# A change to a kernel

A Trainium2 kernel in raw Bass. Each change is traced through the code before it is run; then its result is given, and at the end why.

## The inputs

From the reference program:

~~~python
kernel_name = 'mk_macaron_d1_jaxref_r8_e3f896'
~~~

The reference program's inputs, by name, type and shape:

~~~text
L0_attn_x: float32 [1, 2048, 128]
L0_attn_wq: float32 [128, 128]
L0_attn_bq: float32 [128]
L0_attn_wk: float32 [128, 128]
L0_attn_bk: float32 [128]
L0_attn_wv: float32 [128, 128]
L0_attn_bv: float32 [128]
L0_attn_wo: float32 [128, 128]
L0_attn_bo: float32 [128]
L0_ffn_W_fc: float32 [512, 128]
L0_ffn_ln_w: float32 [512]
L0_ffn_ln_b: float32 [512]
L0_ffn_W_proj: float32 [128, 512]
~~~

## The kernel

This version passes the check below. Parts that the changes do not touch are left out, as marked.

~~~python
from contextlib import ExitStack
import numpy as np
import concourse.bass as bass
from concourse import mybir
F32 = mybir.dt.float32
BF16 = mybir.dt.bfloat16
ALU = mybir.AluOpType
ACT = mybir.ActivationFunctionType
AX = mybir.AxisListType
P = 128
S = 2048
D = 128
H = 512
NH = 16
HD = D // NH
NT = S // P
CT = 4
NC = NT // CT
CS = CT * P
KH = H // P
LN_EPS = 1e-5
ABS_EPS = 1e-6
Q_PART = (0, 1, 0, 1, 2, 0)
K_PART = (0, 1, 1, 0, 0, 2)
HR = 64
R_QK = len(Q_PART) * HD
R_ALL = R_QK + 3
PAIRS = NH // 2
SCALE = float(1.0 / np.sqrt(np.float32(HD)))
TURNS = 2 * PAIRS // 2
VW = 2 * HD
VCOLS = NH * VW + 32 - VW
A_STEP = 2 * CT * 2
B_STEP = 2 * NT
BATCH = 4
NB = B_STEP // BATCH
LEAD = 25
PRING = 16
NG = NC * PAIRS
UNITS = NG * A_STEP
CUT_AT = 2
SUM_AT = 3
REC_AT = 8
OUT_AT = 4
ROW_DMAS = 4
OD_DMAS = 8
LATE = {(NG - 2, 5): ("O", 0), (NG - 2, 6): ("O", 1), (NG - 2, 7): ("O", 2),
        (NG - 1, 1): ("F", 0), (NG - 1, 3): ("F", 1), (NG - 1, 5): ("F", 2)}
QSTEPS = 12
K_CUT = (9, 12)
WARM = 10
SETUP_V = 9
W_DMAS = 11
C_TILE = CT
C_TWO = 2
C_EXP = 3
C_ONE = 1
C_RING = PRING // BATCH
def rope_tables():
    inv = (1.0 / 10000.0 ** (np.arange(0, HD, 2, dtype=np.float32) / np.float32(HD))).astype(np.float32)
    ang = (np.arange(S, dtype=np.float32)[:, None] * inv[None, :]).astype(np.float32).astype(np.float64)
    cos = np.concatenate([np.cos(ang), np.cos(ang)], 1)
    sin = np.concatenate([-np.sin(ang), np.sin(ang)], 1)
    both = np.stack([cos, sin], 0).astype(np.float32)
    return np.ascontiguousarray(both.reshape(2, NT, P, HD).transpose(2, 0, 1, 3))
def macaron(nc, x, wq, bq, wk, bk, wv, bv, wo, bo, w_fc, ln_w, ln_b, w_proj, out):
    rope_dram = nc.inline_tensor(rope_tables(), name="rope_tables").ap()
    sums = nc.dram_tensor("head_sums", [NG, P, CS], F32, kind="Internal").ap()
    with ExitStack() as ctx:
        def sb(name, shape, dt=F32):
            return ctx.enter_context(nc.sbuf_tensor(name, shape, dt))
        def sem(name):
            return ctx.enter_context(nc.semaphore(name))
        ps = ctx.enter_context(nc.psum_tensor("ps", [P, 8, 512], F32))
        psb = ps[:, :, :].bitcast(BF16)
        FC, TP = 0, 7
        PR = (6, 4)
        TR = (4, 5, 6)
        A0, EXP, PO = 0, (4, 5, 7), 6
        X = sb("X", [P, NT, D])
        X1 = sb("X1", [P, NT, D])
        X2 = sb("X2", [P, NT, D])
        Y = X1
        XB = sb("XB", [P, NT, D])
        ring = sb("ring", [P, PRING, CS])
# ... lines 86 to 88 left out
        XT = ring[:, 3 * KH - 1, :]
# ... lines 90 to 121 left out
        WT = sb("WT", [P, 4, D])
# ... lines 123 to 127 left out
        terms = sb("terms", [P, 2, CT, NH, HR], BF16)
        KT = sb("KT", [P, PAIRS, S], BF16)
        QT = sb("QT", [P, PAIRS, S], BF16)
        XF = QT[:, 0:2, :].rearrange("p j n -> p (j n)").bitcast(F32)
        OT = X[:, :, :].rearrange("p t d -> p (t d)")
        late_rows = terms[:, :, :, :, :].rearrange("p n t h r -> p (n t h r)").bitcast(F32)
        OD = late_rows[:, 0:4 * CS].rearrange("p (s n) -> p s n", s=4)
        xl = late_rows[:, 4 * CS:8 * CS].rearrange("p (c t d) -> p c t d", c=NC, t=CT)
        Vx = sb("Vx", [P, NT, VCOLS])
        mh = sb("mh", [P, 2, A_STEP])
        top = sb("top", [P, 2 * CT])
        cuts = sb("cuts", [P, 2, 2 * CT])
        zeros = sb("zeros", [P, 2 * CT])
        warm_in = sb("warm_in", [P, H], BF16)
        table = sb("table", [P, 2])
        mp = sb("mp", [P, 2, 32], BF16)
        mrow = sb("mrow", [P, 2, 32], BF16)
        outT = sb("outT", [P, 2, CS])
        wo_n = sb("wo_n", [P, D])
        x_in = sem("x_in")
        w_in = sem("w_in")
        wf_in = sem("wf_in")
        ident0 = sem("ident0")
        consts = sem("consts")
# ... lines 152 to 160 left out
        h_ready = sem("h_ready")
        sq_ready = sem("sq_ready")
# ... lines 163 to 166 left out
        x1_ready = sem("x1_ready")
# ... lines 168 to 177 left out
        m_in = [[sem(f"m_in{h}_{j}") for j in range(PAIRS)] for h in range(2)]
        a_ready = sem("a_ready")
        a_free = sem("a_free")
        b_ready = sem("b_ready")
        p_ready = sem("p_ready")
        pv_done = sem("pv_done")
        po_free = sem("po_free")
        m_step = sem("m_step")
        top_ready = sem("top_ready")
        mp_ready = sem("mp_ready")
        rows_ready = sem("rows_ready")
        o_out = [sem(f"o_out{x}") for x in range(2)]
        od_in = sem("od_in")
        od_sum = sem("od_sum")
        od_rec = sem("od_rec")
        ot_ready = sem("ot_ready")
        turned = sem("turned")
        taken = sem("taken")
        o_ready = sem("o_ready")
        y_ready = sem("y_ready")
        y_out = sem("y_out")
        block = ctx.enter_context(nc.Block())
        def row_slots(h, j, c, a):
            to = QT[HR * h + R_QK:HR * h + R_ALL, j, c * CS:(c + 1) * CS]
            return to.rearrange("r (q a n) -> r q a n", q=CT, a=4)[:, :, a, :]
        def late_tiles(bank):
            return ps[:, bank, :].rearrange("p (t d) -> p t d", t=CT)
        def o_tiles(c):
            return late_tiles(A0 + c if c < NC - 1 else FC)
        def f_tiles(c):
            return late_tiles((A0 + 3, A0, A0 + 1, FC + 1)[c])
        def chunk(t, c):
            return t[:, bass.ds(c * CT, CT), :]
        @block.sync
        def _(sp):
            sp.dma_start(wfc_n[:, :, :], w_fc.rearrange("(k p) d -> p k d", p=P)).then_inc(wf_in, 16)
            sp.dma_start(wpj_n[:, :], w_proj).then_inc(wf_in, 16)
            sp.dma_start(X[:, :, :], x.rearrange("a (t p) d -> p (a t) d", p=P)).then_inc(x_in, 16)
            def rows(g):
                j, c = g % PAIRS, g // PAIRS
                sp.wait_ge(rows_ready, g + 1)
                for a in range(4):
                    sp.dma_start(row_slots(0, j, c, a), mrow[32 * a:32 * a + 3 * CT, g % 2, :])\
                        .then_inc(m_in[0][j], 16)
            def sums_out(g):
                sp.wait_ge(po_free, g + C_ONE + 1)
                sp.dma_start(sums[g], outT[:, g % 2, :]).then_inc(o_out[g % 2], 16)
            def sums_in(c):
                for x in range(2):
                    sp.wait_ge(o_out[x], 16 * (c + 1) * PAIRS // 2)
                if c:
                    sp.wait_ge(ot_ready, c)
                for h in range(2):
                    for kind in range(2):
                        for par in range(2):
                            r = HR * h + 32 * par + HD * kind
                            sp.dma_start(OD[HR * h:HR * (h + 1), 2 * kind + par, :],
                                         sums[c * PAIRS:(c + 1) * PAIRS, r:r + HD, :]).then_inc(od_in, 16)
            rows(0)
            for g in range(NG):
                if g:
                    sums_out(g - 1)
                if g + 1 < NG:
                    rows(g + 1)
                if g and g % PAIRS == 0:
                    sums_in(g // PAIRS - 1)
            sums_out(NG - 1)
            sums_in(NC - 1)
            for c in range(NC):
                sp.wait_ge(y_ready, c + 1)
                sp.dma_start(out.rearrange("a (t p) d -> p (a t) d", p=P)[:, c * CT:(c + 1) * CT, :],
                             chunk(Y, c)).then_inc(y_out, 16)
            sp.wait_ge(y_out, 16 * NC)
        @block.gpsimd
        def _(pool):
# ... lines 253 to 261 left out
            g.memset(mp[:, :, :], 0.0).then_inc(ident0, 1)
            pool.wait_ge(ident0, 1)
            g.affine_select(out=ident[:, :], in_=ident[:, :], compare_op=ALU.not_equal, fill=1.0, base=0,
                            pattern=[[-1, P]], channel_multiplier=1)
# ... lines 266 to 272 left out
            g.memset(ones[:, :], 1.0).then_inc(consts, 1)
            pool.wait_ge(consts, 1)
            def ln_scale(which, c, b):
                n = c + NC * which + 1
                pool.wait_ge(ln_mv, n)
                t = slice(b * CT, (b + 1) * CT)
                g.tensor_tensor(ve[:, t], mv[:, t, 1], eps[:, :], ALU.add).then_inc(ln_ve, 1)
                pool.wait_ge(ln_ve, n)
                g.tensor_tensor(rs[:, t], ve[:, t], half_neg[:, :], ALU.pow).then_inc(ln_rs, 1)
            def residual(p, c):
                g.tensor_tensor(chunk(XB, c), chunk((X, X2)[p], c),
                                halfb[:, :].unsqueeze(1).broadcast_to([P, CT, D]), ALU.add).then_inc(xb_ready, 1)
            def hidden_scale(p, c):
                pool.wait_ge(h_var, c + p * NC + 1)
                g.tensor_tensor(rsh[:, :], var4[:, :], half_neg[:, :], ALU.pow).then_inc(h_rs, 1)
# ... lines 288 to 302 left out
            def project_chunk(c, more):
                if more:
                    ln_scale(1, c + 1, 0)
                pool.wait_ge(qk_ev, c * CT + 2 * CT)
                for n in range(2):
                    x4 = qk[:, n, :, :].rearrange("p t (h d) -> p t h d", d=HD)
                    s4 = qs[:, n, :, :].rearrange("p t (h d) -> p t h d", d=HD)
                    sin = rope[:, 1, bass.ds(c * CT, CT), :].unsqueeze(2)
                    half = HD // 2
                    g.tensor_tensor(s4[:, :, :, 0:half], x4[:, :, :, half:HD],
                                    sin[:, :, :, 0:half].broadcast_to([P, CT, NH, half]), ALU.mult)
                    g.tensor_tensor(s4[:, :, :, half:HD], x4[:, :, :, 0:half],
                                    sin[:, :, :, half:HD].broadcast_to([P, CT, NH, half]), ALU.mult)\
                        .then_inc(sin_ready, 1)
                g.tensor_tensor(chunk(X2, c), chunk(X1, c),
                                biasB[:, 3, :].unsqueeze(1).broadcast_to([P, CT, D]), ALU.add).then_inc(xb_ready, 1)
            with pool.Fori(0, NC - 1) as c:
                project_chunk(c, True)
            project_chunk(NC - 1, False)
            MSTEPS = 4
            def cut_max(i):
                done = [0]
                def step(ins):
                    done[0] += 1
                    ins.then_inc(m_step, 1)
                    pool.wait_ge(m_step, i * MSTEPS + done[0])
                def by_head(t):
                    return t.rearrange("p (h q) -> p h q", h=2)
                parts = mp[:, i % 2, 0:2 * 3 * CT].rearrange("p (h r q) -> p h r q", h=2, r=3)
                whole, zero = by_head(top[:, :]), by_head(zeros[:, :])
                left, rest = by_head(cuts[:, 0, :]), by_head(cuts[:, 1, :])
                pool.wait_ge(top_ready, i + 1)
                if i >= 2:
                    pool.wait_ge(rows_ready, i - 1)
                step(g.tensor_tensor(parts[:, :, 0, :], zero, whole, ALU.subtract))
                step(g.tensor_tensor(left, whole, parts[:, :, 0, :], ALU.add))
                step(g.tensor_tensor(parts[:, :, 1, :], zero, left, ALU.subtract))
                step(g.tensor_tensor(rest, left, parts[:, :, 1, :], ALU.add))
                g.tensor_tensor(parts[:, :, 2, :], zero, rest, ALU.subtract).then_inc(mp_ready, 1)
                assert done[0] == MSTEPS
            def rows(i):
                j, c = i % PAIRS, i // PAIRS
                pool.wait_ge(rows_ready, i + 1)
                for a in range(4):
                    g.dma_start(row_slots(1, j, c, a), mrow[32 * a + 3 * CT:32 * a + 6 * CT, i % 2, :])\
                        .then_inc(m_in[1][j], 16)
            def add_sums(c):
                pool.wait_ge(od_in, 16 * OD_DMAS * (c + 1))
                g.tensor_tensor(OD[:, 2, :], OD[:, 2, :], OD[:, 3, :], ALU.add).then_inc(od_sum, 1)
                g.tensor_tensor(OD[:, 0, :], OD[:, 0, :], OD[:, 1, :], ALU.add).then_inc(od_sum, 1)
            def divide(c):
                pool.wait_ge(od_sum, 2 * (c + 1))
                pool.wait_ge(od_rec, c + 1)
                g.tensor_tensor(OT[:, c * CS:(c + 1) * CS], OD[:, 0, :], OD[:, 3, :], ALU.mult).then_inc(ot_ready, 1)
            pool.wait_ge(t_ev, C_EXP + TURNS * NC)
            for i in range(NG):
                cut_max(i)
                rows(i)
                if i >= PAIRS and i % PAIRS == SUM_AT:
                    add_sums(i // PAIRS - 1)
                if i >= PAIRS and i % PAIRS == SUM_AT + 1:
                    divide(i // PAIRS - 1)
            for c in range(NC - 1):
                ln_scale(2, c, c)
                residual(1, c)
            hidden_scale(1, 0)
            add_sums(NC - 1)
            divide(NC - 1)
            hidden_scale(1, 1)
            ln_scale(2, NC - 1, NC - 1)
            residual(1, NC - 1)
            hidden_scale(1, 2)
            hidden_scale(1, 3)
        @block.vector
        def _(dve):
            v = nc.vector
            def rows_of(src, c, i):
                return src[:, bass.ds(c * CT + i, 1), :].rearrange("p t d -> p (t d)")
            def row_stats(src, c, b):
# ... lines 382 to 386 left out
                last.then_inc(ln_mv, 1)
            def norm_rows(which, src, c, b):
                dve.wait_ge(ln_rs, c + NC * which + 1)
                if which < 2:
                    dve.wait_ge(xt_done, c + NC * which + C_ONE)
                for i in range(CT):
                    last = v.tensor_scalar(xl[:, c, i, :] if which == 2 else xn[:, i, :], rows_of(src, c, i), mv[:, b * CT + i, 0:1],
                                           rs[:, b * CT + i:b * CT + i + 1], ALU.subtract, ALU.mult)
                last.then_inc(xn_ready, 1)
# ... lines 396 to 441 left out
            def square(p, c, k):
                dve.wait_ge(h_ready, (c + p * NC) * KH + k + C_TILE + 1)
                v.tensor_tensor(sq[:, k, :], hid[:, k, :], hid[:, k, :], ALU.mult)
            def add_square(k):
                dve.drain()
                return v.tensor_tensor(sqsum[:, k - 1, :], sqsum[:, k - 2, :] if k > 1 else sq[:, 0, :],
                                       sq[:, k, :], ALU.add)
            def results(c):
                return ps[:, PR[c]:PR[c] + 2, 0:2 * (D + 2)].rearrange("p b (t n) -> p b t n", t=2)
            def by_bank(t):
                return t.rearrange("p (b t) -> p b t", b=2)
            def variance(p, c, parity):
                o = results(parity)
                dve.wait_ge(pr_ready, c + p * NC + C_ONE + 1)
                v.tensor_scalar(by_bank(mean2[:, :]), o[:, :, :, D], 2.0 / H, None, ALU.mult)
                v.tensor_scalar(by_bank(var4[:, :]), o[:, :, :, D + 1], 4.0 / H, 4.0 * LN_EPS, ALU.mult, ALU.add)
                dve.drain()
                v.tensor_tensor(msq4[:, :], mean2[:, :], mean2[:, :], ALU.mult)
                dve.drain()
                v.tensor_tensor(var4[:, :], var4[:, :], msq4[:, :], ALU.subtract)
                dve.drain()
                v.tensor_scalar(var4[:, :], var4[:, :], 4.0 * LN_EPS, None, ALU.max).then_inc(h_var, 1)
            def update(p, c, parity):
                o = results(parity)
                dst = (X1, Y)[p]
                dve.wait_ge(xb_ready, c + 2 * p * NC + 1)
                dve.wait_ge(h_rs, c + p * NC + 1)
                for i in range(CT):
                    last = v.scalar_tensor_tensor(rows_of(dst, c, i), o[:, i // 2, i % 2, 0:D],
                                                  rsh[:, i:i + 1], rows_of(XB, c, i), ALU.mult, ALU.add)
                last.then_inc((x1_ready, y_ready)[p], 1)
            def squares(p, c):
                for k in range(KH):
                    square(p, c, k)
                    if k:
                        last = add_square(k)
                last.then_inc(sq_ready, 1)
            def chunk_and_next(p, c, parity):
                square(p, c + 1, 0)
                variance(p, c, parity)
                square(p, c + 1, 1)
                add_square(1)
                square(p, c + 1, 2)
                add_square(2)
                update(p, c, parity)
                square(p, c + 1, 3)
                add_square(3).then_inc(sq_ready, 1)
# ... lines 489 to 500 left out
            def by_head(t, n):
                return t[:, n, :, :].rearrange("p t (h d) -> p (t h) d", d=HD)
            def term(n, r):
                return terms[:, n, :, :, :].rearrange("p t h r -> p (t h) r")[:, :, r * HD:(r + 1) * HD]
            def project_chunk(c, more):
                if more:
                    row_stats(X1, c + 1, 0)
                for i in range(CT):
                    dve.wait_ge(qkv_ready, c * CT + i + 1)
                    v.tensor_tensor(qk[:, :, i, :], ps[:, FC + i, 0:2 * D].rearrange("p (n d) -> p n d", n=2),
                                    biasB[:, 0:2, :], ALU.add)
                    last = v.tensor_tensor(
                        Vx[:, bass.ds(c * CT + i, 1), 0:NH * VW].rearrange("p t (h n) -> p (t h) n", n=VW)[:, :, 0:HD],
                        ps[:, FC + i, 2 * D:3 * D].rearrange("p (h n) -> p h n", n=HD),
                        biasB[:, 2, :].rearrange("p (h n) -> p h n", n=HD), ALU.add)
                    last.then_inc(qk_ev, 1)
                if more:
                    norm_rows(1, X1, c + 1, 0)
                done = [0]
                def step(ins):
                    done[0] += 1
                    ins.then_inc(q_step, 1)
                    return done[0]
                def after(n):
                    dve.wait_ge(q_step, c * QSTEPS + n)
                def cosine(n):
                    return step(v.tensor_tensor(qc[:, n, :, :].rearrange("p t (h d) -> p t h d", d=HD),
                                                qk[:, n, :, :].rearrange("p t (h d) -> p t h d", d=HD),
                                                rope[:, 0, bass.ds(c * CT, CT), :].unsqueeze(2)
                                                .broadcast_to([P, CT, NH, HD]), ALU.mult))
                def rotated(n, cos):
                    after(cos)
                    dve.wait_ge(sin_ready, 2 * c + n + 1)
                    return step(v.tensor_tensor(by_head(qk, n), by_head(qc, n), by_head(qs, n), ALU.add))
                def cut(n, r, whole, ready):
                    after(ready)
                    return step(v.tensor_copy(term(n, r), by_head(whole, n)))
                def rest(n, r, whole, ready):
                    after(ready)
                    return step(v.tensor_tensor(by_head(qc, n), by_head(whole, n), term(n, r), ALU.subtract))
                def last_part(n, r, ready):
                    after(ready)
                    return step(v.tensor_tensor(term(n, r), by_head(qc, n), term(n, 1), ALU.subtract))
                dve.wait_ge(qk_ev, c * CT + 2 * CT)
                cos_q = cosine(0)
                cos_k = cosine(1)
                q = rotated(0, cos_q)
                dve.wait_ge(t_done, c * TURNS + PAIRS // 2)
                q0 = cut(0, 0, qk, q)
                k = rotated(1, cos_k)
                left = rest(0, 0, qk, q0)
                v.tensor_copy(term(0, 2), term(0, 0))
                q1 = cut(0, 1, qc, left)
                v.tensor_copy(term(0, 5), term(0, 0))
                last_part(0, 4, q1)
                v.tensor_copy(term(0, 3), term(0, 1)).then_inc(terms_q, 1)
                dve.wait_ge(t_done, c * TURNS + TURNS)
                k0 = cut(1, 0, qk, k)
                left = rest(1, 0, qk, k0)
                k1 = cut(1, 1, qc, left)
                k2 = last_part(1, 5, k1)
                assert (k0, k2, done[0]) == (*K_CUT, QSTEPS)
            with dve.Fori(0, NC - 1) as c:
                project_chunk(c, True)
            project_chunk(NC - 1, False)
            def row_max(n):
                u = n % A_STEP
                h, q, half_ = u % 2, u // 2 % CT, u // (2 * CT)
                dve.wait_ge(a_ready, n + 1)
                at = (h * CT + q) * 2 + half_
                bank = A0 + 2 * (n % 2)
                v.tensor_reduce(mh[:, n // A_STEP % 2, at:at + 1],
                                ps[:, bank:bank + 2, :].rearrange("p a b -> p (a b)"), AX.X, ALU.max).then_inc(a_free, 1)
            def whole_max(i):
                dve.wait_ge(a_free, (i + 1) * A_STEP)
                if i:
                    dve.wait_ge(mp_ready, i)
                v.tensor_reduce(top[:, :], mh[:, i % 2, :].rearrange("p (m n) -> p m n", n=2), AX.X, ALU.max)\
                    .then_inc(top_ready, 1)
            def max_rows(i):
                dve.wait_ge(mp_ready, i + 1)
                if i >= 2:
                    for h in range(2):
                        dve.wait_ge(m_in[h][(i - 2) % PAIRS], 16 * ROW_DMAS * ((i - 2) // PAIRS + 1))
                v.transpose(mrow[:, i % 2, :], mp[:, i % 2, :]).then_inc(rows_ready, 1)
            def reciprocals(c):
                dve.wait_ge(od_sum, 2 * (c + 1))
                v.reciprocal(OD[:, 3, :], OD[:, 2, :]).then_inc(od_rec, 1)
            for n in range(UNITS):
                row_max(n)
                g, u = n // A_STEP, n % A_STEP
                if u == A_STEP - 1:
                    whole_max(g)
                if g and u == CUT_AT - 1:
                    max_rows(g - 1)
                if g > PAIRS and g % PAIRS == SUM_AT + 1 and u == REC_AT:
                    reciprocals(g // PAIRS - 1)
            max_rows(NG - 1)
            def take(c):
                dve.wait_ge(turned, c + 1)
                v.tensor_copy(XF[:, c * CS:(c + 1) * CS].rearrange("p (t d) -> p t d", t=CT), f_tiles(c)).then_inc(taken, 1)
            def output_chunk(c):
                dve.wait_ge(o_ready, c + 1)
                v.tensor_tensor(chunk(X2, c), o_tiles(c), chunk(X2, c), ALU.add).then_inc(x1_ready, 1)
                dve.wait_ge(x1_ready, c + NC + C_TWO + 1)
                row_stats(X2, c, c)
            dve.wait_ge(xb_ready, 2 * NC)
            for c in range(NC - 1):
                output_chunk(c)
            dve.wait_ge(b_ready, (NG - 4) * B_STEP)
            for c in range(NC - 1):
                norm_rows(2, X2, c, c)
                if c:
                    take(c - 1)
            take(NC - 2)
            squares(1, 0)
            chunk_and_next(1, 0, 0)
            reciprocals(NC - 1)
            chunk_and_next(1, 1, 1)
            output_chunk(NC - 1)
            variance(1, 2, 0)
            norm_rows(2, X2, NC - 1, NC - 1)
            update(1, 2, 0)
            take(NC - 1)
            squares(1, NC - 1)
            variance(1, NC - 1, 1)
            update(1, NC - 1, 1)
        @block.scalar
        def _(act):
            a = nc.scalar
            act.dma_start(lnw[:, :], ln_w.rearrange("(k p) -> p k", p=P), allow_slow_non_contiguous=True)\
# ... lines 632 to 634 left out
            for n, w in enumerate((wq, wk, wv, wo)):
                act.dma_start(w_n[:, n, :], w).then_inc(w_in, 16)
            for n, b in enumerate((bq, bk, bv, bo)):
                act.dma_start(biasB[:, n, :], b.partition_broadcast(P)).then_inc(w_in, 16)
            act.dma_start(rope[:, :, :, :], rope_dram).then_inc(w_in, 16)
            def take_xt(slot, c, to):
                act.wait_ge(xt_done, c + NC * slot + C_ONE + 1)
                a.copy(to, ps[:, TP, :]).then_inc(xt_ready, 1)
            def gelu(p, c, k):
                act.wait_ge(fc_ready, (c + p * NC) * KH + k + 1)
                a.activation(hid[:, k, :], ps[:, FC + k, :], ACT.Gelu).then_inc(h_ready, 1)
            def take_xf(c):
                take_xt(0, c, XF[:, c * CS:(c + 1) * CS])
            def ffn(p):
# ... lines 649 to 655 left out
                with act.Fori(1, NC) as c:
                    act.wait_ge(hid_used, c + p * NC + C_ONE)
                    act.wait_ge(sq_ready, c + p * NC + C_ONE)
                    for k in range(KH):
                        gelu(p, c, k)
            act.wait_ge(consts, 1)
            a.activation(table[:, 0:1], half_neg[:, 0:1], ACT.Gelu)
            ffn(0)
            act.wait_ge(v_set, 2)
            def project_chunk(c, more):
                if more:
                    take_xt(1, c + 1, XT)
                tk = terms[:, 1, :, :, :].rearrange("p t h r -> p (t h) r")
                def copy_part(to, r):
                    return a.copy(tk[:, :, to * HD:(to + 1) * HD], tk[:, :, r * HD:(r + 1) * HD])
                act.wait_ge(q_step, c * QSTEPS + K_CUT[0])
                copy_part(3, 0)
                copy_part(4, 0)
                act.wait_ge(q_step, c * QSTEPS + K_CUT[1])
                copy_part(2, 1).then_inc(terms_k, 1)
                for m in range(TURNS):
                    to, e = (QT, KT)[m // 4], m % 4
                    act.wait_ge(t_done, c * TURNS + m + TURNS + 1)
                    a.copy(to[:, 2 * e:2 * e + 2, bass.ds(c * CS, CS)],
                           psb[:, TR[m % 3], :].rearrange("p (j n) -> p j n", j=2)).then_inc(t_ev, 1)
            take_xt(1, 0, XT)
            with act.Fori(0, NC - 1) as c:
                project_chunk(c, True)
            project_chunk(NC - 1, False)
            def exp_tile(g, k):
                n = g * B_STEP + k
                act.wait_ge(b_ready, n + 1)
                if k % BATCH == 0:
                    act.wait_ge(pv_done, n // BATCH + 1)
                a.activation(ring[:, n % PRING, :], ps[:, EXP[n % C_EXP], :], ACT.Exp, scale=SCALE).then_inc(p_ready, 1)
            def take_out(g):
                act.wait_ge(pv_done, (g + 1) * NB + C_RING)
                if g >= 2:
                    act.wait_ge(o_out[g % 2], 16 * (g // 2))
                a.copy(outT[:, g % 2, :], ps[:, PO, :]).then_inc(po_free, 1)
            for g in range(NG):
                for k in range(B_STEP):
                    exp_tile(g, k)
                    if g and k == OUT_AT:
                        take_out(g - 1)
            take_out(NG - 1)
            ffn(1)
        @block.tensor
        def _(pe):
            t = nc.tensor
            def put_xt(slot, c):
                pe.wait_ge(xn_ready, c + NC * slot + 1)
                pe.wait_ge(xt_ready, c + NC * slot + C_ONE)
                for i in range(CT):
                    last = t.transpose(ps[:, TP, i * P:(i + 1) * P], xn[:, i, :], ident[:, :])
                last.then_inc(xt_done, 1)
            def expand_block(p, c, k):
                pe.wait_ge(h_ready, (c + p * NC) * KH + k + 1)
                t.matmul(ps[:, FC + k, :], WfcT[:, k * P:(k + 1) * P], XF[:, bass.ds(c * CS, CS)],
                         start=True, stop=True).then_inc(fc_ready, 1)
            def expand(p, c):
                for k in range(KH):
                    expand_block(p, c, k)
            def warm(n, bank):
                for _ in range(n):
                    t.matmul(ps[:, bank, 0:H], identb[:, :], warm_in[:, :], start=True, stop=True)
            pe.wait_ge(consts, 1)
            pe.wait_ge(setup_v, 1)
            t.matmul(ps[:, TP, 0:2], ones[:, :], asum[:, :], start=True, stop=True).then_inc(setup_p, 1)
            pe.wait_ge(setup_v, 5)
            for n in range(2):
# ... lines 727 to 766 left out
            def sum_squares(p, c, parity):
                pe.wait_ge(sq_ready, c + p * NC + C_ONE + 1)
                for i in range(CT):
                    last = t.matmul(out_tile(i, parity)[:, D + 1:D + 2], sqsum[:, KH - 2, i * P:(i + 1) * P],
                                    ones[:, 0:1], start=True, stop=True)
                last.then_inc(pr_ready, 1)
            def both(p, c, parity):
                contract(p, c, parity)
                sum_squares(p, c, parity)
# ... lines 776 to 781 left out
            both(0, NC - 1, 1)
            pe.wait_ge(h_ready, NC * KH + C_TILE)
            def project(c):
                pe.wait_ge(xt_ready, c + NC + C_ONE + 1)
                for i in range(CT):
                    pe.wait_ge(qk_ev, c * CT + i + 1)
                    t.matmul(ps[:, FC + i, 0:3 * D], XT[:, i * P:(i + 1) * P],
                             WT[:, 0:3, :].rearrange("p n d -> p (n d)"), start=True, stop=True).then_inc(qkv_ready, 1)
            def turn_terms(c, m):
                n, e = m // 4, m % 4
                if e == 0:
                    pe.wait_ge((terms_q, terms_k)[n], c + C_ONE + 1)
                pe.wait_ge(t_ev, c * TURNS + (C_EXP if m < 3 else m + 1))
                for j in range(2):
                    for i in range(CT):
# ... lines 797 to 801 left out
            project(0)
            pe.wait_ge(x1_ready, NC + C_TWO)
            with pe.Fori(0, NC - 1) as c:
                put_xt(1, c + 1)
                project(c + 1)
                for m in range(TURNS):
                    turn_terms(c, m)
            def max_mm(m):
                n, x = m // 2, m % 2
                g, u = n // A_STEP, n % A_STEP
                j, c = g % PAIRS, g // PAIRS
                h, q, half = u % 2, u // 2 % CT, u // (2 * CT)
                rows = slice(HR * h, HR * h + R_QK)
                if x == 0 and n >= 2:
                    pe.wait_ge(a_free, n - 1)
                at = c * CS + q * P
                mm = t.matmul(ps[:, A0 + 2 * (n % 2) + x, :], QT[rows, j, at:at + P],
                              KT[rows, j, (2 * half + x) * 512:(2 * half + x + 1) * 512], start=True, stop=True)
                if x:
                    mm.then_inc(a_ready, 1)
            def exp_mm(g, k):
                b, r4 = k // BATCH, k % BATCH
                h, kt = r4 // 2, 2 * b + r4 % 2
                n, j, c = g * B_STEP + k, g % PAIRS, g // PAIRS
                rows = slice(HR * h, HR * h + R_ALL)
                if k == 0:
                    for h in range(2):
                        pe.wait_ge(m_in[h][j], (c + 1) * 16 * ROW_DMAS)
                if n >= C_EXP:
                    pe.wait_ge(p_ready, n + 1)
                t.matmul(ps[:, EXP[n % C_EXP], :], KT[rows, j, kt * P:(kt + 1) * P], QT[rows, j, c * CS:(c + 1) * CS],
                         start=True, stop=True).then_inc(b_ready, 1)
            def pv_batch(g, b):
                if b == 0:
                    pe.wait_ge(po_free, g + C_ONE)
                pe.wait_ge(p_ready, g * B_STEP + (b + 1) * BATCH + C_EXP)
                for r4 in range(BATCH):
                    h, kt = r4 // 2, 2 * b + r4 % 2
                    col = (2 * (g % PAIRS) + h) * VW
                    mm = t.matmul(ps[32 * r4:32 * r4 + 32, PO, :], Vx[:, kt, col:col + 32],
                                  ring[:, (b * BATCH + r4) % PRING, :], start=(b == 0), stop=(b == NB - 1))
                mm.then_inc(pv_done, 1)
            def late(kind, c):
                if kind == "O":
                    pe.wait_ge(ot_ready, c + 1)
                    if c < NC - 1:
                        pe.wait_ge(a_free, UNITS)
                    else:
                        pe.wait_ge(h_ready, (c - 1 + NC) * KH + C_TILE + 1)
                    for i in range(CT):
                        at = c * CS + i * P
                        last = t.matmul(o_tiles(c)[:, i, :], OT[:, at:at + P], WT[:, 3, :], start=True, stop=True)
                    last.then_inc(o_ready, 1)
                else:
                    pe.wait_ge(xn_ready, c + 2 * NC + 1)
                    if c == NC - 1:
                        pe.wait_ge(h_ready, (c - 1 + NC) * KH + C_TILE + 2)
                    for i in range(CT):
                        last = t.transpose(f_tiles(c)[:, i, :], xl[:, c, i, :], ident[:, :])
                    last.then_inc(turned, 1)
            for m in range(TURNS):
                turn_terms(NC - 1, m)
                if m == 2:
                    pe.wait_ge(qk_ev, NT + C_TILE)
                    pe.wait_ge(t_ev, TURNS * NC // 2 + C_EXP)
                if m >= 2:
                    for x in range(2):
                        max_mm(2 * (m - 2) + x)
            for m in range(2 * (TURNS - 2), 2 * LEAD):
                if m == A_STEP:
                    pe.wait_ge(t_ev, TURNS * NC + C_EXP)
                max_mm(m)
                if m >= A_STEP and m % 2:
                    warm(1, EXP[1])
            pe.wait_ge(xt_ready, 2 * NC + C_ONE)
            for g in range(NG):
                for k in range(B_STEP):
                    n = g * B_STEP + k
                    exp_mm(g, k)
                    if n + 2 * LEAD < 2 * UNITS:
                        max_mm(n + 2 * LEAD)
                    if k % BATCH == BATCH - 1:
                        b = n // BATCH - 1
                        if b >= 0:
                            pv_batch(b // NB, b % NB)
                        if (g, k // BATCH) in LATE:
                            late(*LATE[g, k // BATCH])
            pv_batch(NG - 1, NB - 1)
            pe.wait_ge(taken, NC - 1)
            expand(1, 0)
            pe.wait_ge(p_ready, NG * B_STEP + C_EXP)
            pe.wait_ge(po_free, NG + C_ONE)
            expand(1, 1)
            both(1, 0, 0)
            expand(1, 2)
            both(1, 1, 1)
            late("O", NC - 1)
            both(1, 2, 0)
            late("F", NC - 1)
            pe.wait_ge(taken, NC)
            expand(1, 3)
            both(1, 3, 1)
_INS = ['L0_attn_x', 'L0_attn_wq', 'L0_attn_bq', 'L0_attn_wk', 'L0_attn_bk', 'L0_attn_wv', 'L0_attn_bv',
        'L0_attn_wo', 'L0_attn_bo', 'L0_ffn_W_fc', 'L0_ffn_ln_w', 'L0_ffn_ln_b', 'L0_ffn_W_proj']
_OUTS = [((1, S, D), 'float32')]
def kernel(**inputs):
    import numpy as _np
    import concourse.bacc as _bacc
# ... lines 910 to 913 left out
    for name in _INS:
        a = _np.ascontiguousarray(inputs[name])
        arrays[f"in_{name}_dram"] = a
        args.append(nc.dram_tensor(f"in_{name}_dram", a.shape, _mybir.dt.from_np(a.dtype), kind="ExternalInput").ap())
    for i, (shape, dtype) in enumerate(_OUTS):
        dt = _mybir.dt.from_np(_np.dtype(dtype))
        args.append(nc.dram_tensor(f"out_{i}_dram", shape, dt, kind="ExternalOutput").ap())
# ... lines 921 to 924 left out
~~~

## The check

Each version is built for the chip and then run in the instruction-level simulator with its race detector on. The run must end, and the outputs must be finite and agree with the reference within bounds. A version can fail by a data race, a semaphore race, a deadlock, NaN or inf, wrong values, a read of memory that it has not written, or a refusal by the build. The simulator fills memory that was never written with NaN and refuses most reads of bytes that still belong to an earlier tile.

## Change 1, to the kernel above

~~~diff
--- before.py
+++ after.py
@@ -30,22 +30,21 @@
 TURNS = 2 * PAIRS // 2
 VW = 2 * HD
 VCOLS = NH * VW + 32 - VW
-A_STEP = 2 * CT * 2
+A_STEP = CT * NC
 B_STEP = 2 * NT
-BATCH = 4
-NB = B_STEP // BATCH
+QH = CS // 2
+PV_LAG = 2
 LEAD = 25
 PRING = 16
 NG = NC * PAIRS
 UNITS = NG * A_STEP
 CUT_AT = 2
-SUM_AT = 3
-REC_AT = 8
-OUT_AT = 4
+REC_AT = 6
+OUT_AT = 2
 ROW_DMAS = 4
-OD_DMAS = 8
-LATE = {(NG - 2, 5): ("O", 0), (NG - 2, 6): ("O", 1), (NG - 2, 7): ("O", 2),
-        (NG - 1, 1): ("F", 0), (NG - 1, 3): ("F", 1), (NG - 1, 5): ("F", 2)}
+OD_DMAS = 4
+LATE = {(NG - 2, 23): ("O", 0), (NG - 2, 27): ("O", 1), (NG - 2, 31): ("O", 2),
+        (NG - 1, 7): ("F", 0), (NG - 1, 15): ("F", 1), (NG - 1, 23): ("F", 2)}
 QSTEPS = 12
 K_CUT = (9, 12)
 WARM = 10
@@ -55,7 +54,7 @@
 C_TWO = 2
 C_EXP = 3
 C_ONE = 1
-C_RING = PRING // BATCH
+C_RING = PRING // 2
 def rope_tables():
     inv = (1.0 / 10000.0 ** (np.arange(0, HD, 2, dtype=np.float32) / np.float32(HD))).astype(np.float32)
     ang = (np.arange(S, dtype=np.float32)[:, None] * inv[None, :]).astype(np.float32).astype(np.float64)
@@ -65,7 +64,6 @@
     return np.ascontiguousarray(both.reshape(2, NT, P, HD).transpose(2, 0, 1, 3))
 def macaron(nc, x, wq, bq, wk, bk, wv, bv, wo, bo, w_fc, ln_w, ln_b, w_proj, out):
     rope_dram = nc.inline_tensor(rope_tables(), name="rope_tables").ap()
-    sums = nc.dram_tensor("head_sums", [NG, P, CS], F32, kind="Internal").ap()
     with ExitStack() as ctx:
         def sb(name, shape, dt=F32):
             return ctx.enter_context(nc.sbuf_tensor(name, shape, dt))
@@ -131,10 +129,10 @@
         XF = QT[:, 0:2, :].rearrange("p j n -> p (j n)").bitcast(F32)
         OT = X[:, :, :].rearrange("p t d -> p (t d)")
         late_rows = terms[:, :, :, :, :].rearrange("p n t h r -> p (n t h r)").bitcast(F32)
-        OD = late_rows[:, 0:4 * CS].rearrange("p (s n) -> p s n", s=4)
+        OD = late_rows[:, 0:4 * CS].rearrange("p (c s n) -> p c s n", c=2, s=2)
         xl = late_rows[:, 4 * CS:8 * CS].rearrange("p (c t d) -> p c t d", c=NC, t=CT)
         Vx = sb("Vx", [P, NT, VCOLS])
-        mh = sb("mh", [P, 2, A_STEP])
+        mh = sb("mh", [P, 2, 2, CT, NC])
         top = sb("top", [P, 2 * CT])
         cuts = sb("cuts", [P, 2, 2 * CT])
         zeros = sb("zeros", [P, 2 * CT])
@@ -142,7 +140,7 @@
         table = sb("table", [P, 2])
         mp = sb("mp", [P, 2, 32], BF16)
         mrow = sb("mrow", [P, 2, 32], BF16)
-        outT = sb("outT", [P, 2, CS])
+        outT = sb("outT", [P, 2, QH])
         wo_n = sb("wo_n", [P, D])
         x_in = sem("x_in")
         w_in = sem("w_in")
@@ -186,9 +184,7 @@
         top_ready = sem("top_ready")
         mp_ready = sem("mp_ready")
         rows_ready = sem("rows_ready")
-        o_out = [sem(f"o_out{x}") for x in range(2)]
-        od_in = sem("od_in")
-        od_sum = sem("od_sum")
+        o_out = [[sem(f"o_out{h}_{x}") for x in range(2)] for h in range(2)]
         od_rec = sem("od_rec")
         ot_ready = sem("ot_ready")
         turned = sem("turned")
@@ -200,6 +196,10 @@
         def row_slots(h, j, c, a):
             to = QT[HR * h + R_QK:HR * h + R_ALL, j, c * CS:(c + 1) * CS]
             return to.rearrange("r (q a n) -> r q a n", q=CT, a=4)[:, :, a, :]
+        def sum_rows(h, kind, half, g):
+            j, c = g % PAIRS, g // PAIRS
+            r, to = 64 * h + 32 * half + HD * kind, 64 * h + HD * j
+            return (OD[to:to + HD, c % 2, kind, half * QH:(half + 1) * QH], outT[r:r + HD, g % 2, :])
         def late_tiles(bank):
             return ps[:, bank, :].rearrange("p (t d) -> p t d", t=CT)
         def o_tiles(c):
@@ -219,30 +219,21 @@
                 for a in range(4):
                     sp.dma_start(row_slots(0, j, c, a), mrow[32 * a:32 * a + 3 * CT, g % 2, :])\
                         .then_inc(m_in[0][j], 16)
-            def sums_out(g):
+            def sums(g):
                 sp.wait_ge(po_free, g + C_ONE + 1)
-                sp.dma_start(sums[g], outT[:, g % 2, :]).then_inc(o_out[g % 2], 16)
-            def sums_in(c):
-                for x in range(2):
-                    sp.wait_ge(o_out[x], 16 * (c + 1) * PAIRS // 2)
-                if c:
-                    sp.wait_ge(ot_ready, c)
-                for h in range(2):
-                    for kind in range(2):
-                        for par in range(2):
-                            r = HR * h + 32 * par + HD * kind
-                            sp.dma_start(OD[HR * h:HR * (h + 1), 2 * kind + par, :],
-                                         sums[c * PAIRS:(c + 1) * PAIRS, r:r + HD, :]).then_inc(od_in, 16)
+                if g >= 2 * PAIRS and g % PAIRS == 0:
+                    sp.wait_ge(ot_ready, g // PAIRS - 1)
+                for kind in range(2):
+                    for half in range(2):
+                        to, at = sum_rows(0, kind, half, g)
+                        sp.dma_start(to, at).then_inc(o_out[0][g % 2], 16)
             rows(0)
             for g in range(NG):
                 if g:
-                    sums_out(g - 1)
+                    sums(g - 1)
                 if g + 1 < NG:
                     rows(g + 1)
-                if g and g % PAIRS == 0:
-                    sums_in(g // PAIRS - 1)
-            sums_out(NG - 1)
-            sums_in(NC - 1)
+            sums(NG - 1)
             for c in range(NC):
                 sp.wait_ge(y_ready, c + 1)
                 sp.dma_start(out.rearrange("a (t p) d -> p (a t) d", p=P)[:, c * CT:(c + 1) * CT, :],
@@ -346,28 +337,34 @@
                 for a in range(4):
                     g.dma_start(row_slots(1, j, c, a), mrow[32 * a + 3 * CT:32 * a + 6 * CT, i % 2, :])\
                         .then_inc(m_in[1][j], 16)
-            def add_sums(c):
-                pool.wait_ge(od_in, 16 * OD_DMAS * (c + 1))
-                g.tensor_tensor(OD[:, 2, :], OD[:, 2, :], OD[:, 3, :], ALU.add).then_inc(od_sum, 1)
-                g.tensor_tensor(OD[:, 0, :], OD[:, 0, :], OD[:, 1, :], ALU.add).then_inc(od_sum, 1)
+            def sums(i):
+                pool.wait_ge(po_free, i + C_ONE + 1)
+                if i >= 2 * PAIRS and i % PAIRS == 0:
+                    pool.wait_ge(ot_ready, i // PAIRS - 1)
+                for kind in range(2):
+                    for half in range(2):
+                        to, at = sum_rows(1, kind, half, i)
+                        g.dma_start(to, at).then_inc(o_out[1][i % 2], 16)
             def divide(c):
-                pool.wait_ge(od_sum, 2 * (c + 1))
                 pool.wait_ge(od_rec, c + 1)
-                g.tensor_tensor(OT[:, c * CS:(c + 1) * CS], OD[:, 0, :], OD[:, 3, :], ALU.mult).then_inc(ot_ready, 1)
+                g.tensor_tensor(OT[:, c * CS:(c + 1) * CS], OD[:, c % 2, 0, :], OD[:, c % 2, 1, :], ALU.mult)\
+                    .then_inc(ot_ready, 1)
             pool.wait_ge(t_ev, C_EXP + TURNS * NC)
+            cut_max(0)
+            rows(0)
             for i in range(NG):
-                cut_max(i)
-                rows(i)
-                if i >= PAIRS and i % PAIRS == SUM_AT:
-                    add_sums(i // PAIRS - 1)
-                if i >= PAIRS and i % PAIRS == SUM_AT + 1:
+                if i:
+                    sums(i - 1)
+                if i + 1 < NG:
+                    cut_max(i + 1)
+                    rows(i + 1)
+                if i > PAIRS and i % PAIRS == 1:
                     divide(i // PAIRS - 1)
             for c in range(NC - 1):
                 ln_scale(2, c, c)
                 residual(1, c)
+            sums(NG - 1)
             hidden_scale(1, 0)
-            add_sums(NC - 1)
-            divide(NC - 1)
             hidden_scale(1, 1)
             ln_scale(2, NC - 1, NC - 1)
             residual(1, NC - 1)
@@ -565,17 +562,16 @@
             project_chunk(NC - 1, False)
             def row_max(n):
                 u = n % A_STEP
-                h, q, half_ = u % 2, u // 2 % CT, u // (2 * CT)
+                q, kb = u % CT, u // CT
+                bank = A0 + 2 * (n % 2)
                 dve.wait_ge(a_ready, n + 1)
-                at = (h * CT + q) * 2 + half_
-                bank = A0 + 2 * (n % 2)
-                v.tensor_reduce(mh[:, n // A_STEP % 2, at:at + 1],
-                                ps[:, bank:bank + 2, :].rearrange("p a b -> p (a b)"), AX.X, ALU.max).then_inc(a_free, 1)
+                v.tensor_reduce(mh[:, n // A_STEP % 2, :, q, kb], ps[:, bank:bank + 2, :], AX.X, ALU.max)\
+                    .then_inc(a_free, 1)
             def whole_max(i):
                 dve.wait_ge(a_free, (i + 1) * A_STEP)
                 if i:
                     dve.wait_ge(mp_ready, i)
-                v.tensor_reduce(top[:, :], mh[:, i % 2, :].rearrange("p (m n) -> p m n", n=2), AX.X, ALU.max)\
+                v.tensor_reduce(top[:, :], mh[:, i % 2, :, :, :].rearrange("p h q n -> p (h q) n"), AX.X, ALU.max)\
                     .then_inc(top_ready, 1)
             def max_rows(i):
                 dve.wait_ge(mp_ready, i + 1)
@@ -584,8 +580,10 @@
                         dve.wait_ge(m_in[h][(i - 2) % PAIRS], 16 * ROW_DMAS * ((i - 2) // PAIRS + 1))
                 v.transpose(mrow[:, i % 2, :], mp[:, i % 2, :]).then_inc(rows_ready, 1)
             def reciprocals(c):
-                dve.wait_ge(od_sum, 2 * (c + 1))
-                v.reciprocal(OD[:, 3, :], OD[:, 2, :]).then_inc(od_rec, 1)
+                for h in range(2):
+                    for x in range(2):
+                        dve.wait_ge(o_out[h][x], 16 * OD_DMAS * (c + 1) * PAIRS // 2)
+                v.reciprocal(OD[:, c % 2, 1, :], OD[:, c % 2, 1, :]).then_inc(od_rec, 1)
             for n in range(UNITS):
                 row_max(n)
                 g, u = n // A_STEP, n % A_STEP
@@ -593,7 +591,7 @@
                     whole_max(g)
                 if g and u == CUT_AT - 1:
                     max_rows(g - 1)
-                if g > PAIRS and g % PAIRS == SUM_AT + 1 and u == REC_AT:
+                if g > PAIRS and g % PAIRS == 1 and u == REC_AT:
                     reciprocals(g // PAIRS - 1)
             max_rows(NG - 1)
             def take(c):
@@ -614,15 +612,24 @@
                     take(c - 1)
             take(NC - 2)
             squares(1, 0)
+            reciprocals(NC - 1)
+            dve.wait_ge(od_rec, NC)
+            v.tensor_tensor(OT[:, (NC - 1) * CS:NC * CS], OD[:, (NC - 1) % 2, 0, :], OD[:, (NC - 1) % 2, 1, :],
+                            ALU.mult).then_inc(ot_ready, 1)
             chunk_and_next(1, 0, 0)
-            reciprocals(NC - 1)
+            output_chunk(NC - 1)
             chunk_and_next(1, 1, 1)
-            output_chunk(NC - 1)
+            norm_rows(2, X2, NC - 1, NC - 1)
+            take(NC - 1)
             variance(1, 2, 0)
-            norm_rows(2, X2, NC - 1, NC - 1)
+            square(1, NC - 1, 0)
+            square(1, NC - 1, 1)
+            add_square(1)
             update(1, 2, 0)
-            take(NC - 1)
-            squares(1, NC - 1)
+            square(1, NC - 1, 2)
+            add_square(2)
+            square(1, NC - 1, 3)
+            add_square(3).then_inc(sq_ready, 1)
             variance(1, NC - 1, 1)
             update(1, NC - 1, 1)
         @block.scalar
@@ -685,14 +692,15 @@
             def exp_tile(g, k):
                 n = g * B_STEP + k
                 act.wait_ge(b_ready, n + 1)
-                if k % BATCH == 0:
-                    act.wait_ge(pv_done, n // BATCH + 1)
+                if k % 2 == 0:
+                    act.wait_ge(pv_done, n // 2 + 1)
                 a.activation(ring[:, n % PRING, :], ps[:, EXP[n % C_EXP], :], ACT.Exp, scale=SCALE).then_inc(p_ready, 1)
             def take_out(g):
-                act.wait_ge(pv_done, (g + 1) * NB + C_RING)
+                act.wait_ge(pv_done, (g + 1) * NT + C_RING)
                 if g >= 2:
-                    act.wait_ge(o_out[g % 2], 16 * (g // 2))
-                a.copy(outT[:, g % 2, :], ps[:, PO, :]).then_inc(po_free, 1)
+                    for h in range(2):
+                        act.wait_ge(o_out[h][g % 2], 16 * OD_DMAS * (g // 2))
+                a.copy(outT[:, g % 2, :], ps[:, PO, 0:QH]).then_inc(po_free, 1)
             for g in range(NG):
                 for k in range(B_STEP):
                     exp_tile(g, k)
@@ -810,36 +818,38 @@
                 n, x = m // 2, m % 2
                 g, u = n // A_STEP, n % A_STEP
                 j, c = g % PAIRS, g // PAIRS
-                h, q, half = u % 2, u // 2 % CT, u // (2 * CT)
+                h, q, kb = 1 - x, u % CT, u // CT
                 rows = slice(HR * h, HR * h + R_QK)
                 if x == 0 and n >= 2:
                     pe.wait_ge(a_free, n - 1)
                 at = c * CS + q * P
-                mm = t.matmul(ps[:, A0 + 2 * (n % 2) + x, :], QT[rows, j, at:at + P],
-                              KT[rows, j, (2 * half + x) * 512:(2 * half + x + 1) * 512], start=True, stop=True)
+                mm = t.matmul(ps[:, A0 + 2 * (n % 2) + h, :], QT[rows, j, at:at + P],
+                              KT[rows, j, kb * CS:(kb + 1) * CS], start=True, stop=True)
                 if x:
                     mm.then_inc(a_ready, 1)
             def exp_mm(g, k):
-                b, r4 = k // BATCH, k % BATCH
-                h, kt = r4 // 2, 2 * b + r4 % 2
+                kt, h = k // 2, k % 2
                 n, j, c = g * B_STEP + k, g % PAIRS, g // PAIRS
                 rows = slice(HR * h, HR * h + R_ALL)
                 if k == 0:
-                    for h in range(2):
-                        pe.wait_ge(m_in[h][j], (c + 1) * 16 * ROW_DMAS)
+                    for x in range(2):
+                        pe.wait_ge(m_in[x][j], (c + 1) * 16 * ROW_DMAS)
                 if n >= C_EXP:
                     pe.wait_ge(p_ready, n + 1)
                 t.matmul(ps[:, EXP[n % C_EXP], :], KT[rows, j, kt * P:(kt + 1) * P], QT[rows, j, c * CS:(c + 1) * CS],
                          start=True, stop=True).then_inc(b_ready, 1)
-            def pv_batch(g, b):
-                if b == 0:
+            def pv_tile(n):
+                g, kt = n // NT, n % NT
+                if kt == 0:
                     pe.wait_ge(po_free, g + C_ONE)
-                pe.wait_ge(p_ready, g * B_STEP + (b + 1) * BATCH + C_EXP)
-                for r4 in range(BATCH):
-                    h, kt = r4 // 2, 2 * b + r4 % 2
+                pe.wait_ge(p_ready, 2 * (n + 1) + C_EXP)
+                for h in range(2):
                     col = (2 * (g % PAIRS) + h) * VW
-                    mm = t.matmul(ps[32 * r4:32 * r4 + 32, PO, :], Vx[:, kt, col:col + 32],
-                                  ring[:, (b * BATCH + r4) % PRING, :], start=(b == 0), stop=(b == NB - 1))
+                    for half in range(2):
+                        r = 64 * h + 32 * half
+                        mm = t.matmul(ps[r:r + 32, PO, 0:QH], Vx[:, kt, col:col + 32],
+                                      ring[:, (2 * n + h) % PRING, half * QH:(half + 1) * QH],
+                                      start=(kt == 0), stop=(kt == NT - 1))
                 mm.then_inc(pv_done, 1)
             def late(kind, c):
                 if kind == "O":
@@ -880,13 +890,12 @@
                     exp_mm(g, k)
                     if n + 2 * LEAD < 2 * UNITS:
                         max_mm(n + 2 * LEAD)
-                    if k % BATCH == BATCH - 1:
-                        b = n // BATCH - 1
-                        if b >= 0:
-                            pv_batch(b // NB, b % NB)
-                        if (g, k // BATCH) in LATE:
-                            late(*LATE[g, k // BATCH])
-            pv_batch(NG - 1, NB - 1)
+                    if k % 2 and n // 2 >= PV_LAG:
+                        pv_tile(n // 2 - PV_LAG)
+                    if (g, k) in LATE:
+                        late(*LATE[g, k])
+            for n in range(NG * NT - PV_LAG, NG * NT):
+                pv_tile(n)
             pe.wait_ge(taken, NC - 1)
             expand(1, 0)
             pe.wait_ge(p_ready, NG * B_STEP + C_EXP)
@@ -894,10 +903,10 @@
             expand(1, 1)
             both(1, 0, 0)
             expand(1, 2)
+            late("O", NC - 1)
             both(1, 1, 1)
-            late("O", NC - 1)
+            late("F", NC - 1)
             both(1, 2, 0)
-            late("F", NC - 1)
             pe.wait_ge(taken, NC)
             expand(1, 3)
             both(1, 3, 1)
~~~

### Trace

1. Hunk by hunk.
- Constants: `A_STEP = CT * NC` is 16 as before; `QH` 256; `PV_LAG` 2; `REC_AT` 8→6; `OUT_AT` 4→2; `OD_DMAS` 8→4; `LATE` is keyed by k; `C_RING` 4→8; `LEAD` stays 25.
- The DRAM `sums`, `od_in` and `od_sum` go away; `o_out` becomes a 2×2 list.
- `OD` is now [P, 2, 2, CS], `mh` [P, 2, 2, CT, NC], `outT` [P, 2, QH].
- `sum_rows` copies outT to OD directly. SP issues h=0 and Pool issues h=1.
- Pool: `cut_max` runs one group ahead; `add_sums` goes; `divide` moves to i%8==1.
- DVE: `row_max` reduces two banks into two values; `reciprocals` waits on `o_out` and moves to g%8==1, u==6; the tail is reordered.
- ACT: `pv_done` is counted per key tile; `take_out` reads 0:QH.
- PE: `max_mm` pairs the two heads; `exp_mm` alternates heads; `pv_tile` replaces `pv_batch`; the late calls move.

2. Shapes and places. `late_rows` has 2·4·16·64 BF16 values, which is 4096 fp32 = 8·CS. OD takes the first 4·CS and `xl` the rest, so they stay disjoint. `sum_rows` sends rows r = 64h+32·half+8·kind of outT to partitions 64h+8j, columns half·256 onward. For h=1, half=1, kind=1, r=104 and the rows end at 112. For j=7, `to` ends at 128. Both are in bounds, and the head layout matches the former `OD[HR*h..., ]` fill. These are SBUF to SBUF DMAs, so PSUM is not touched.

3. Does OD overwrite `terms` while they are still read, now that the first write comes at group 0? SP and Pool both `wait_ge(po_free, g + C_ONE + 1)`. `take_out(0)` on ACT follows ACT's waits on `t_done` for every turn, so PE's reads have finished. Part of the body of `turn_terms` is left out, its `t_done` increment too, but the waits of that semaphore chain are printed. Closed.

4. Are the `o_out` counts exact? Each group adds 4·16 = 64 per h on parity g%2. `take_out(g)` waits for 64·(g//2): g=2 waits 64 and g=8 waits 256. So group 8's DMAs cannot start until groups 0, 2, 4 and 6 have landed. `reciprocals(0)` waits 16·4·1·8//2 = 256, which only those groups can supply. No ambiguous wait.

5. OD reuse. Group 16 writes c%2=0 after `wait_ge(ot_ready, 1)`, and `divide(0)` follows `od_rec`. The slot is free by then. Closed.

6. Ring and PO. Exp n writes slot n%16 and `pv_tile(n)` reads (2n+h)%16, the same numbers. ACT at even n waits `pv_done >= n//2 + 1`; with the starting credit of 8 that means tile n//2−8 has been consumed. The line giving that credit is left out. The four PO matmuls land in four quadrants, 0, 32, 64 and 96, each with its own `start`. The Trainium skill states that zero regions are per bank and quadrant, so they do not clear one another.

7. `max_mm`: h=1 goes first into bank +1, then h=0 into bank +0 with the increment. These are different row tiles in different banks, and the Trainium skill states that MATMULs complete in program order, so `a_ready` on the second covers both. `row_max` writes [P,2] into `mh[:, i, :, q, kb]`; each element is filled once over u = 0..15. Legal.

8. Does the Pool or SP order stall? Pool at i=8 does `sums(7)` and then `cut_max(9)`. `max_rows(9)` on DVE is at g=10, u=1, unit 161, whose matmul 322 is issued at exp n=272 (group 8, k=16). `take_out(7)` is due around group 8, k=3, well before. This place does not stall on its own.

9. Is the new position of `reciprocals` late enough? On DVE it fires when `g > PAIRS and g % PAIRS == 1 and u == REC_AT`, first at g=9, u=6, which is unit 150, right after `row_max(150)`. It waits `o_out` ≥ 256 on all four semaphores, so it needs group 7's sums to have landed.

10. What does group 7's sum need? `sums(7)` on SP and Pool waits `po_free >= 9`, which `take_out(7)` gives. ACT calls it in group 8 after `exp_tile(8, 2)` (`k == OUT_AT`), so `b_ready >= 259` is needed, i.e. `exp_mm(8,2)` at n=258. It also waits `pv_done >= 8*16 + 8`, so `pv_tile(127)` is needed; `n // 2 - PV_LAG` equals 127 at n=259.

11. Where can PE get to while DVE waits? Each exp n is followed by `max_mm(n + 50)`. Unit 150 is matmuls 300 and 301, issued at n=250 and 251, in group 7 at k=26 and 27. At n=252 unit 151 needs `a_free >= 150`: present. At n=254 unit 152 needs 151: `row_max(150)` supplied it. At n=256 `exp_mm(8,0)` issues, then `max_mm(306)` is unit 153, x=0, and runs `pe.wait_ge(a_free, n - 1)` with n−1 = 152. That increment is `row_max(151)`, which stands behind `reciprocals(0)` in DVE's stream.

12. The cycle: DVE in `reciprocals(0)` waits for group 7's DMAs; they wait for `take_out(7)` on ACT; ACT stops at `exp_tile(8,1)`, whose `b_ready >= 258` needs `exp_mm(8,1)`; that stands behind `max_mm(306)` on PE, which waits for DVE. Could another source raise `a_free`? `row_max` holds its only printed increment, and `whole_max` counts it from zero as (i+1)·16. Could exp_mm(8,0) block earlier? Its `m_in` rows come from `max_rows(8)` at g=9, u=1, already passed. So the stall is at n=256 on every schedule.

13. Was the old position safe? g=12, u=8 is unit 200, matmul 400 at n=350 in group 10, long after group 7's output. The move to g=9, u=6 outran the 25-unit lead: PE would have to reach n=259, whose matmul 309 belongs to unit 154.

14. The tail, briefly: DVE's `reciprocals(NC - 1)` and multiply wait on `od_rec`, and PE's late "O" waits `ot_ready` 4. Execution does not get that far.

15. Weighing. Layout, counts and slot reuse close. The fault found is certain: a four-engine circular wait at the start of exp group 8, before any output is written. The forecast is a hang.

Verdict before the run: it deadlocks (chance of passing: 4 in 100).

### Result

The version deadlocked.

~~~text
DeadlockException: Deadlock detected!
simulate(): machine quiescent with 43 timeline(s) still parked — deadlock:
  core 0 I-136: parked on SemWait { wait: SyncWait { sync_type: semaphore, id: 152, ant_name: Some("po_free"), wait_mode: sem_ge_imm, wait_value: Some(9), wait_reg: None }, receive_overhead_ns: 0 }
  core 0 I-2054: parked on SemWait { wait: SyncWait { sync_type: semaphore, id: 158, ant_name: Some("o_out0_1"), wait_mode: sem_ge_imm, wait_value: Some(256), wait_reg: None }, receive_overhead_ns: 11 }
  core 0 I-3990: parked on SemWait { wait: SyncWait { sync_type: semaphore, id: 149, ant_name: Some("b_ready"), wait_mode: sem_ge_imm, wait_value: Some(258), wait_reg: None }, receive_overhead_ns: 8 }
  core 0 I-702: parked on SemWait { wait: SyncWait { sync_type: semaphore, id: 152, ant_name: Some("po_free"), wait_mode: sem_ge_imm, wait_value: Some(9), wait_reg: None }, receive_overhead_ns: 8 }
  core 0 I-8107: parked on SemWait { wait: SyncWait { sync_type: semaphore, id: 148, ant_name: Some("a_free"), wait_mode: sem_ge_imm, wait_value: Some(152), wait_reg: None }, receive_overhead_ns: 29 }
[cut]
~~~

## Trying a fix

Step 12 names the cycle: `a_free` 152, `b_ready` 258, `po_free` 9, `o_out0_1` 256. `REC_AT` must let PE reach n=259, so it must be at least 8. Likewise `late("O", NC - 1)` awaits `gelu(1, 2, 0)`, which likely needs the later `both(1, 1, 1)`.

~~~diff
--- before.py
+++ after.py
@@ -40,5 +40,5 @@
 UNITS = NG * A_STEP
 CUT_AT = 2
-REC_AT = 6
+REC_AT = 12
 OUT_AT = 2
 ROW_DMAS = 4
@@ -904,6 +904,6 @@
             both(1, 0, 0)
             expand(1, 2)
+            both(1, 1, 1)
             late("O", NC - 1)
-            both(1, 1, 1)
             late("F", NC - 1)
             both(1, 2, 0)
~~~

With `REC_AT` 12, `row_max(156)` precedes the wait, so PE passes n=259 and `take_out(7)` can run; `divide(0)` still comes later on Pool. In the tail, `both(1, 1, 1)` releases `hid`, `gelu(1, 2, 0)` runs, and late O follows, for which DVE's `output_chunk(3)` waits. The `hid_used` increment is left out, as are the bodies of `contract` and `row_stats`, so a race in the reordered tail is the main risk. Chance of passing: 80 in 100.

The patched version passed the check.

The pass confirms that `REC_AT` 12 cures the cycle: `reciprocals(0)` now follows unit 156. The patched version was not run on a chip. No run tested the swapped tail calls alone, so their need is unproven. The reason given for the swap rests on left-out lines, the `hid_used` increment and the starting credits of `hid_used` and `h_ready`. The swap gives up the change's late O before `both(1, 1, 1)`; the late F before `both(1, 2, 0)` stays.

## Why change 1 failed

The rule comes from the code: a wait must not block the work that meets it. DVE frees the banks that PE needs to go on, so `reciprocals(0)` may stand only behind the units that carry PE through `pv_tile(127)`. Before the change its wait came after unit 12·16+8 = 200, far past that point.

A chip would hang too, as the waits themselves are circular.

The trace in hindsight. The forecast was right. Steps 9 to 12 decided it, and they hold.

Step 4 is false in one phrase. After naming groups 0, 2, 4 and 6 it says of the 256 "which only those groups can supply". `reciprocals` also waits on `o_out[h][1]`, which groups 1, 3, 5 and 7 supply, and the parked wait is of that parity. Step 9 names group 7 correctly, so the finding stands.

Step 3 leans on the left-out body of `turn_terms`, and step 6 on the left-out line of the starting credit. Step 14 errs in saying that `reciprocals(NC - 1)` waits on `od_rec`: it waits on the four `o_out` semaphores and raises `od_rec`, and only the multiply waits on that. Step 14 also does not weigh PE's `h_ready` wait in the late "O". The failing version never reached its tail, and the patched version ran it with two PE calls swapped, so neither result settles whether the tail as changed would have run.

To carry over. When a wait is moved earlier on an engine whose later instructions free another engine's buffers, compute how far that other engine can run on its lead. Then check that this reaches the instruction that meets the wait; here n = 256 was reached and n = 259 was needed.
